# Split-run storage for the moving matmul operands: the `y` blocks, the `rhs` ring and the `y1_out` items, with their writers and the PE reads

A Trainium2 kernel in raw Bass, reviewed for correctness before it was run.

## The reference

~~~python
import numpy as np
import jax
import jax.numpy as jnp
def _softmax(x, axis=-1):
    return jax.nn.softmax(x, axis=axis)
def _gelu(x):
    return jax.nn.gelu(x, approximate=True)
def _silu(x):
    return jax.nn.silu(x)
def _sigmoid(x):
    return jax.nn.sigmoid(x)
def _layernorm(x, axis=-1, eps=1e-05):
    m = jnp.mean(x, axis=axis, keepdims=True)
    v = jnp.var(x, axis=axis, keepdims=True)
    return (x - m) / jnp.sqrt(v + eps)
def _scatter_add(tgt, idx, src, axis=0):
    return tgt.at[idx].add(src)
def _segment_sum(src, seg, n):
    return jax.ops.segment_sum(src, seg, n)
kernel_name = 'mk_adaln_ffn_d1_seqx_r4_7f282e'
def setup_inputs(seed: int=0):
    np.random.seed(seed)
    _w = jnp.asarray
    def _rec_inputs():
        import jax
        import jax.numpy as jnp
        _rk = jax.random.key(seed)
        x = -7.109e-05 + 0.9999 * jax.random.normal(jax.random.fold_in(_rk, 1), (32, 64, 1024), jnp.float32)
        _lenS = 64 - jax.random.randint(jax.random.fold_in(_rk, 7), (32,), 0, max(1, 64 // 4) + 1, jnp.int32)
        _lenS2 = 64 - jax.random.randint(jax.random.fold_in(_rk, 8), (32,), 0, max(1, 64 // 4) + 1, jnp.int32)
        itok_B_0_15 = jax.random.randint(jax.random.fold_in(_rk, 11), (32,), 0, 16, jnp.int32)
        return (x, itok_B_0_15)
    x, itok_B_0_15 = _rec_inputs()
    def _L0_cond_setup():
        import jax, jax.numpy as jnp
        import numpy as np
        B, C, T = (64, 64, 1024)
        S, D = (16, 64)
        key = jax.random.key(seed)
        k1, k2, k3 = jax.random.split(key, 3)
        x = jax.random.normal(k1, (B, C, T), dtype=jnp.float32)
        condition = jax.random.randint(k2, (B,), 0, S, dtype=jnp.int64)
        bound = float(np.sqrt(6.0 / C))
        weights = jax.random.uniform(k3, (S, C, D), dtype=jnp.float32, minval=-bound, maxval=bound)
        return {'x': x, 'condition': condition, 'weights': weights}
    _L0_cond_all = _L0_cond_setup()
    _L0_cond_in = {k: v for k, v in _L0_cond_all.items() if k in ('weights',)}
    del _L0_cond_all
    def _L0_ffn_setup():
        import jax, jax.numpy as jnp
        import numpy as np
        B, S, D, F = (4, 512, 1024, 4096)
        key = jax.random.key(seed)
        k = jax.random.split(key, 5)
        scale_in = 1.0 / np.sqrt(D)
        scale_out = 1.0 / np.sqrt(F)
        return {'input': jax.random.normal(k[0], (B, S, D), dtype=jnp.float32), 'inter_w': jax.random.normal(k[1], (D, F), dtype=jnp.float32) * scale_in, 'inter_b': jax.random.normal(k[2], (F,), dtype=jnp.float32) * 0.02, 'output_w': jax.random.normal(k[3], (F, D), dtype=jnp.float32) * scale_out, 'output_b': jax.random.normal(k[4], (D,), dtype=jnp.float32) * 0.02}
    _L0_ffn_all = _L0_ffn_setup()
    _L0_ffn_in = {k: v for k, v in _L0_ffn_all.items() if k in ('inter_w', 'inter_b', 'output_w', 'output_b')}
    del _L0_ffn_all
    return {'x': x, 'itok_B_0_15': itok_B_0_15, 'L0_cond_weights': _L0_cond_in['weights'], 'L0_ffn_inter_w': _L0_ffn_in['inter_w'], 'L0_ffn_inter_b': _L0_ffn_in['inter_b'], 'L0_ffn_output_w': _L0_ffn_in['output_w'], 'L0_ffn_output_b': _L0_ffn_in['output_b']}
def reference(x, itok_B_0_15, L0_cond_weights, L0_ffn_inter_w, L0_ffn_inter_b, L0_ffn_output_w, L0_ffn_output_b):
    import jax
    import jax.numpy as jnp
    def _L0_cond_ref(x, condition, weights):
        import jax, jax.numpy as jnp
        import numpy as np
        B, C, T = (64, 64, 1024)
        S, D = (16, 64)
        W = weights[condition]
        return jnp.einsum('bct,bcd->bdt', x, W)
    def _L0_ffn_ref(input, inter_w, inter_b, output_w, output_b):
        import jax, jax.numpy as jnp
        import numpy as np
        B, S, D, F = (4, 512, 1024, 4096)
        h = jax.nn.gelu(jnp.einsum('bsd,df->bsf', input, inter_w) + inter_b, approximate=True)
        out = jnp.einsum('bsf,fd->bsd', h, output_w) + output_b
        return out
    x = x + _L0_ffn_ref(_L0_cond_ref(x, itok_B_0_15, L0_cond_weights), L0_ffn_inter_w, L0_ffn_inter_b, L0_ffn_output_w, L0_ffn_output_b)
    return x
_drawn_inputs = setup_inputs
def setup_inputs(seed=0):
    import zlib
    import numpy as np
    out = dict(_drawn_inputs(seed))
    spreads = {}
    factors = {'L0_ffn_inter_b': 5.585, 'L0_ffn_output_b': 3.976}
    for name, (base, spread) in spreads.items():
        noise = np.random.default_rng([zlib.crc32(name.encode()), seed]).standard_normal(out[name].shape)
        drawn = base * np.exp(spread * noise) if base else spread * noise
        out[name] = jnp.asarray(drawn.astype(out[name].dtype))
    for name, factor in factors.items():
        out[name] = (out[name] * factor).astype(out[name].dtype)
    return out
~~~

## The kernel before

This version passed the check below.

Parts that the change does not touch are left out, as marked.

~~~python
from contextlib import ExitStack
import concourse.bass as bass
from concourse import mybir
F32 = mybir.dt.float32
F32R = mybir.dt.float32r
I32 = mybir.dt.int32
ALU = mybir.AluOpType
ACT = mybir.ActivationFunctionType
P = 128
BANK = 512
KIB = 1024
BASE = 1152
PRODUCTS = 7
FRESH = (0, 1, 5)
ROLE = (0, 1, 0, 1, 0, 1, 0)
RANK = 26
TARGETS = ((("10", 1),), (("01", 1),), (("30", -1),), (("00", 1), ("30", 1)), (("00", -1),),
           (("31", 1),), (("30", 1), ("31", 1)), (("21", -1),), (("01", -1),), (("31", -1),),
           (("20", -1), ("30", -1), ("31", -1)), (("30", -1),), (("10", 1), ("31", 1)), (), (("00", -1),), (("20", -1),),
           (("00", 1), ("01", 1), ("10", -1), ("11", -1)), (("01", -1), ("11", 1)), (("10", 1), ("11", 1)), (("21", 1),),
           (("20", 1),), (("00", -1), ("30", -1)), (("11", -1), ("21", 1)), (("11", -1), ("21", 1)), (("10", -1),),
           (("21", -1),))
FRESH2 = (0, 1, 6, 7, 8, 10, 17, 18, 19, 20, 21, 25)
P_PART = (0, 1, 15, 16, 4, None, 3, None, 5, None, 6, 7, None, None, 8, 6, 9, 10, 11, 12, None, 2, 13, 12, 14, 13)
Q_PART = (None, None, None, None, None, 0, None, 1, None, 2, 3, 4, 3, 5, None, 6, None, 3, 7, 8, 7, None, 7, None, None, 9)
P_PARTS, Q_PARTS = 17, 10
SUM_0 = (15, 16, 4)
SUM_2 = (3,)
BUFFER = (0, 1, 0, 0, 3, 0, 2, 0, 1, 2, 0, 6, 5, 2, 1, 4, 3, 0, 2, 5, 0, 3, 0, 2, 1, 0)
MIX = {2: 0, 3: 1, 6: 2, 5: 3, 7: 4, 9: 5, 10: 6, 11: 7, 13: 8, 17: 9, 14: 10, 18: 11, 20: 12, 21: 13, 22: 14, 23: 15, 24: 16, 25: 17}
# ... lines 31 to 33 left out
def build(nc, x, itok, cond_w, w1, b1, w2, b2, out):
    B, C, D = x.shape
    SETS = cond_w.shape[0]
    F = w1.shape[1]
    PER = P // C
    PASSES = 2
    TILES = B // PER // PASSES
    KB = D // P
    KH = KB // 2
    GROUP = 512
    NG = F // GROUP
    GROUPS = PASSES * NG
    CHUNKS = 2 * PRODUCTS
    S1STEPS = GROUPS * CHUNKS
    KS = NG
    RING = 3
    WARM = 11
    HRING = 5
    PAIRS = RANK * KS // 2
    TB = 4
    NPART = 10
# ... lines 55 to 60 left out
    p_mem = nc.dram_tensor("p_mem", [P_PARTS, NG // 2, P, 2, BANK], F32, kind="Internal").ap()
    q_mem = nc.dram_tensor("q_mem", [Q_PARTS, NG // 2, P, 2, BANK], F32, kind="Internal").ap()
    y_raw_mem = nc.dram_tensor("y_raw_mem", [KH, P, 4, BANK], F32, kind="Internal").ap()
    y_mem = nc.dram_tensor("y_mem", [PRODUCTS, P, 2, KH, BANK], F32, kind="Internal").ap()
    with ExitStack() as ctx:
        def at(name, kib, shape, dt=F32):
            return nc.alloc_sbuf_tensor_at(name, [P, *shape], dt, offset=BASE + int(kib * KIB))
        def sem(name):
            return ctx.enter_context(nc.semaphore(name))
        w2_buf = [at(f"w2_buf{i}", k, [KS, BANK]) for i, k in enumerate((0, 16, 32, 48, 96, 128, 200))]
        OUT = {b: at(f"out{b}", k, [TB, BANK]) for b, k in
# ... lines 72 to 90 left out
        y1_in = at("y1_in", 184, [4, BANK])
        y1_out = [at(f"y1_out{i}", 192 + 4 * i, [2, BANK], F32R) for i in range(2)]
        cond_all = at("cond_all", 204, [SETS, C])[0:C]
        wdiag = at("wdiag", 208, [PASSES * TILES, P])
# ... lines 95 to 99 left out
        ps = ctx.enter_context(nc.psum_tensor("ps", [P, 8, BANK], F32))
# ... lines 101 to 130 left out
        tile_done = sem("tile_done")
        kept_act = sem("kept_act")
        y1_taken = sem("y1_taken")
        y_hi = sem("y_hi")
# ... lines 135 to 139 left out
        c11_gelu, c12_gelu, c21_gelu, c22_gelu = (sem(f"{n}_gelu") for n in ("c11", "c12", "c21", "c22"))
        y1_hi = sem("y1_hi")
        b1_ready = sem("b1_ready")
        kept_dve = sem("kept_dve")
        y_t = sem("y_t")
        y_split = sem("y_split")
        lhs_lo = sem("lhs_lo")
        rhs_lo = sem("rhs_lo")
        c11_added, c12_added, c22_added = (sem(f"{n}_added") for n in ("c11", "c12", "c22"))
        part_made = [sem(f"part_made{i}") for i in range(NPART)]
        part_begun = sem("part_begun")
        mixed = sem("mixed")
        acc_added = sem("acc_added")
        y1_t = sem("y1_t")
        y1_split = sem("y1_split")
        block = ctx.enter_context(nc.Block())
        def blk(b):
            return slice(b * P, (b + 1) * P)
        def step1(n, c):
            return n * CHUNKS + c
        def step2(t, q=0):
            return S1STEPS + t * KS + q
        def rhs_n(t, q=0):
            return t * KS + q
        def bank1(n, role, p):
            return 4 * (n % 2) + 2 * role + p
        def bank2(t, tb):
            return 4 * (t % 2) + tb
        def w1_part(n, c):
            i, p = divmod(c, 2)
            raw = w1_raw[n % 2]
            lo, hi = slice(p * P, (p + 1) * P), slice((2 + p) * P, (3 + p) * P)
            return (raw[:, 0:KH, lo], s1_w[:, :, lo], s2_w[:, :, lo], s4_w[:, :, lo],
                    raw[:, 0:KH, hi], raw[:, KH:KB, lo], raw[:, KH:KB, hi])[i]
        def split1(s, part):
            return lhs[s % RING][:, part, :].rearrange("p (k f) -> p k f", k=KH)
        def w2_part(t, q):
            return w2_buf[BUFFER[t]][:, q, :]
        def h_part(t, q):
            return h_raw[(t * KS + q) // 2 % HRING][:, q % 2, :]
        def summed(n):
            return P_PART[2 * n // KS] is not None and Q_PART[2 * n // KS] is not None
        def sums(n):
            return sum(summed(i) for i in range(n % HRING, n + 1, HRING))
        def blocks(n):
            return (c11, c12, c22, c21) if n < NG - 1 else (g11, g12, g22, g21)
        def kept(k, n):
            first, second = {4: (32, 16), 7: (16, 0), 8: (32, 0)}.get(k, (16, 16))
            return first * min(n, NG) + second * max(n - NG, 0)
        def wait_kept(engine, k, n):
            if n > NG and k == 8:
# ... lines 191 to 193 left out
            elif n > 0:
                engine.wait_ge(part_kept[k], kept(k, n))
        def y1_item(n, c):
            slot = 6 * (n - 1) + c // 2 - 1
            kb, i = divmod(slot, PRODUCTS + 2)
            return kb * PRODUCTS + i - 2 if 0 < n < NG - 1 and c in range(2, CHUNKS, 2) and i >= 2 else None
        ALL_ACT, ALL_DVE = 10, 6
        BEHIND = (1, 1, 3, 3, 5, 5, 7, 9)
        def which(engine, i):
            return engine.value_load(itok_sb[0:1, i:i + 1], min_val=0, max_val=SETS - 1)
        def pick(i, number):
            j, s = divmod(i, PER)
            rows = slice(s * C, (s + 1) * C)
            return wdiag[rows, j:j + 1, rows], cond_all[:, bass.ds(number, 1), :]
        def out_of(dram, b):
            i, n = int(b[0]), int(b[1])
            return dram[i // 2, :, TB * (i % 2):TB * (i % 2 + 1), n * BANK:(n + 1) * BANK]
        ENDS = (slice(0, BANK // 2), slice(BANK // 2, BANK))
        LAST = RANK - 1
        ADDED = adds(LAST - 1)
        @block.sync
        def _(sp):
            def load_w1(n):
# ... lines 217 to 219 left out
                for k in range(2):
# ... lines 221 to 224 left out
                    sp.dma_start(w1_raw[i][:, k * KH:(k + 1) * KH, cols],
                                 w1_v[:, k * KH:(k + 1) * KH, g * GROUP + cols.start:g * GROUP + cols.stop]).then_inc(w1_in[i][k], 16)
            def keep(mem, i, n, tile, done):
                g = n % NG
# ... lines 229 to 261 left out
            def keep_second(n, c):
# ... lines 263 to 276 left out
                if c == 5:
                    keep_part(q_mem, 2, n, 5)
                    keep_part(q_mem, 8, n, 6)
                    keep_part(q_mem, 6, n, 4)
            def keep_y1(item):
                kb, i = divmod(item, PRODUCTS)
                sp.wait_ge(y1_split, item + 1)
                sp.dma_start(y_mem[i][:, :, kb, :], y1_out[item % 2][:].bitcast(F32)).then_inc(y1_kept[item % 2], 16)
                if i == PRODUCTS - 1 and kb + 1 < KH:
                    sp.dma_start(y1_in[:], y_raw_mem[kb + 1]).then_inc(y1_back, 16)
            def load_y(i):
                if i == 0:
# ... lines 289 to 324 left out
            for n in range(GROUPS):
                for c in range(CHUNKS):
# ... lines 327 to 332 left out
                    if (n, c) == (1, 2):
                        for i in range(2):
                            sp.wait_ge(y1_staged[i], 32 * TB)
                        sp.dma_start(y1_in[:], y_raw_mem[0]).then_inc(y1_back, 16)
                    if y1_item(n, c) is not None:
                        keep_y1(y1_item(n, c))
# ... lines 339 to 440 left out
            for tb in range(TB):
                sp.wait_ge(acc_added, ADDED + 2 + tb)
                cols = slice(0, BANK) if tb < TB - 1 else ENDS[0]
                sp.dma_start(out_of(out_tok, "21")[:, tb, cols], OUT["21"][:, tb, cols]).then_inc(out_done, 16)
            sp.wait_ge(out_done, 16 * (7 + TB))
            sp.wait_ge(out_ended, 16)
        @block.gpsimd
        def _(pool):
# ... lines 449 to 453 left out
            for i in range(0, TILES * PER, 3):
                to, of = pick(i, which(pool, i) if i > 0 else number)
                nc.gpsimd.tensor_copy(to, of).then_inc(picked[0], 1)
            pool.wait_ge(picked[0], 6)
            def picks1(first_j, end_j):
                for i in range((TILES + first_j) * PER, (TILES + end_j) * PER):
                    to, of = pick(i, which(pool, i))
                    nc.gpsimd.tensor_copy(to, of).then_inc(picked1, 1)
                pool.wait_ge(picked1, end_j * PER)
            def sum_part(i, n, k, done):
                g = n % NG
                pool.dma_start(p_mem[i, g // 2, :, g % 2, :], part[k][:], accum_op=ALU.add).then_inc(done, 16)
            def sum_0(n):
                if n == NG:
# ... lines 468 to 507 left out
            def add_b2(b):
# ... lines 509 to 513 left out
                for tb in range(TB):
                    pool.dma_start(OUT[b][:, tb, :], b2[cols].partition_broadcast(P), accum_op=ALU.add).then_inc(b2_in[b], 16)
            def add_second(n):
                t, u = divmod(n, KS // 2)
# ... lines 518 to 524 left out
            for n in range(PAIRS):
                if n == 60:
                    add_b2("11")
                if summed(n):
                    add_second(n)
        @block.tensor
        def _(pe):
            def cond(n):
                for j in range(n * TB, (n + 1) * TB):
# ... lines 534 to 536 left out
                    for kb in range(KB):
                        if j < 2 and kb == KH:
                            pe.wait_ge(x0_in[j], 16)
                        if j == TB:
                            pe.wait_ge(kept_dve if kb % 2 else kept_act, kb // 2 + 1)
                        last = nc.tensor.matmul(ps[:, kb, blk(j - n * TB)], x0[:, j, blk(kb)], wdiag[:, j, :],
                                                start=True, stop=True)
                        if j == n * TB + TB - 1:
                            last.then_inc(cond_done, 1)
            def cond1(j):
                pe.wait_ge(x1_in[j], 16)
                pe.wait_ge(picked1, PER * (j + 1))
                if j < 2:
                    pe.wait_ge(kept_act, ALL_ACT)
                    pe.wait_ge(kept_dve, ALL_DVE)
                else:
                    pe.wait_ge(y1_taken, 2 * (j - 1))
                for kb in range(KB):
                    last = nc.tensor.matmul(ps[:, 4 + 2 * (j % 2) + kb // KH, blk(kb % KH)], x1[j][:, blk(kb)],
                                            wdiag[:, TILES + j, :], start=True, stop=True)
                    if kb % KH == KH - 1:
                        last.then_inc(cond1_done, 1)
            def first(n, c):
                i, p = divmod(c, 2)
                s = step1(n, c)
                bank = bank1(n, ROLE[i], p)
                if i == 0 and n >= 2:
                    pe.wait_ge(c21_gelu, 2 * (n - 2) + p + 1)
                elif i == 0 and n == 0:
                    pe.wait_ge(kept_dve if p else kept_act, KH + 1)
                elif i == 0:
                    pe.wait_ge(y1_taken, 2 * TILES)
                if i == 1 and n == 0:
                    pe.wait_ge(kept_dve if p else kept_act, KH + 2)
                if i == 1 and n >= 2:
                    pe.wait_ge(c11_added, 2 * (n - 2) + p + 1)
# ... lines 573 to 575 left out
                    pe.wait_ge(p5_copied, 2 * n + p + 1)
                if i == 4:
                    pe.wait_ge(s2_copied, 2 * n + p + 1)
                if i == 5:
                    pe.wait_ge(c12_added, 2 * n + p + 1)
                if i == 6:
                    pe.wait_ge(c22_added, 2 * n + p + 1)
                if n == NG and p == 0:
                    pe.wait_ge(y_in[i], 16)
                pe.wait_ge(lhs_lo, s + 1)
                hi, lo = split1(s, 0), split1(s, 1)
                for k in range(KH):
                    if (n, p) == (0, 0) and k % 2 == 0:
                        pe.wait_ge(y_split, 2 * i + k // 2 + 1)
                    for u, (w, part) in enumerate(((hi, 0), (hi, 1), (lo, 0))):
                        last = nc.tensor.matmul(ps[:, bank, :], w[:, k, :], y[i][:, part, k, :],
                                                start=(i in FRESH and k == 0 and u == 0),
                                                stop=(k == KH - 1 and u == 2), skip_group_check=True)
                last.then_inc(step_done, 1)
            def second(t, q):
                s, r = step2(t, q), rhs_n(t, q) % RING
                pe.wait_ge(lhs_lo, s + 1)
                pe.wait_ge(rhs_lo, rhs_n(t, q) + 1)
                for tb in range(TB):
                    if q == 0 and t >= 2 and tb % 2 == 0:
                        pe.wait_ge(acc_added, adds(t - 3) + (tb // 2 + 1) * len(TARGETS[t - 2]))
                    if q == 0 and t < 2 and tb == 0:
                        pe.wait_ge(c21_gelu, 2 * (GROUPS - 1 + t))
                        pe.wait_ge(c11_added, 2 * (GROUPS - 1 + t))
                    for u, (a, w) in enumerate(((0, 0), (0, 1), (1, 0))):
                        last = nc.tensor.matmul(ps[:, bank2(t, tb), :], lhs[s % RING][:, a, blk(tb)], rhs[r][:, w, :],
                                                start=(t in FRESH2 and q == 0 and u == 0),
                                                stop=(q == KS - 1 and u == 2), skip_group_check=True)
                last.then_inc(step_done, 1)
            def last_two():
                t, q = LAST, KS - 2
                s, r = step2(t, q), rhs_n(t, q)
                pe.wait_ge(lhs_lo, s + 2)
                pe.wait_ge(rhs_lo, r + 2)
                for tb in range(TB):
                    if tb == TB - 1:
                        pe.wait_ge(acc_added, ADDED + 1)
                    for e, cols in enumerate(ENDS if tb == TB - 1 else (slice(0, BANK),)):
                        bank = bank2(t - e, tb)
                        for i in range(2):
                            for u, (a, w) in enumerate(((0, 0), (0, 1), (1, 0))):
                                last = nc.tensor.matmul(ps[:, bank, cols], lhs[(s + i) % RING][:, a, blk(tb)],
                                                        rhs[(r + i) % RING][:, w, cols],
                                                        start=(e == 1 and i == 0 and u == 0),
                                                        stop=(i == 1 and u == 2), skip_group_check=True)
                        last.then_inc(tile_done, 1)
            pe.wait_ge(ones_made, 1)
            for i in range(WARM):
                nc.tensor.matmul(ps[:, i % 2, 0:P], ones[:, 0:P], ones[:, P:2 * P], start=True, stop=True)
            pe.wait_ge(wdiag_zero, 2)
            for n in range(2):
                cond(n)
            for n in range(GROUPS):
                for c in range(CHUNKS):
                    first(n, c)
                    if n == 0:
                        for j in range(TILES):
                            if BEHIND[j] == c:
                                cond1(j)
            for t in range(RANK):
                for q in range(KS if t < LAST else KS - 2):
                    second(t, q)
            last_two()
        @block.scalar
        def _(act):
            def y_keep(n):
                for kb in ((0, 2, 4, 6), (0, 2, 4, 5, 6, 7))[n]:
                    act.wait_ge(cond_done, n * KB + kb + 1)
                    to = ((b11, b12), (b21, b22))[kb // KH][n]
                    nc.scalar.activation(to[:, kb % KH, :], ps[:, kb, :], ACT.Copy).then_inc(kept_act, 1)
            def y1_take(j):
                for k in range(2):
                    act.wait_ge(cond1_done, 2 * j + k + 1)
                    if j >= 2 and k == 0:
                        act.wait_ge(y1_staged[j % 2], 32 * (j // 2))
                    nc.scalar.activation(y1_stage[j % 2][:, k * KH:(k + 1) * KH, :].rearrange("p k t -> p (k t)"),
                                         ps[:, 4 + 2 * (j % 2) + k, :], ACT.Copy).then_inc(y1_taken, 1)
            def y_high(i):
                for u in range(2):
                    if i in (0, 3, 5):
                        act.wait_ge(kept_act, {0: u + 1, 3: ALL_ACT, 5: ALL_ACT}[i])
                        act.wait_ge(kept_dve, {0: u + 1, 3: ALL_DVE, 5: ALL_DVE}[i])
                    else:
                        act.wait_ge(y_t, 2 * (0, 1, 2, 0, 3, 0, 4)[i] + u - 1)
                    whole = (b11, t1_y, t2_y, b22, t3_y, b21, t4_y)[i]
                    half = slice(2 * u, 2 * u + 2)
                    nc.scalar.activation(y[i][:, 0, half, :], whole[:, half, :], ACT.Copy).then_inc(y_hi, 1)
            def high1(n, c):
                i, p = divmod(c, 2)
                s = step1(n, c)
                if s >= RING:
                    act.wait_ge(step_done, s - RING + 1)
                if i == 0 and n == 0:
                    act.wait_ge(a11_in, 16)
                elif i in (0, 5, 6):
                    act.wait_ge(w1_in[n % 2][i != 0], 16 * (n // 2 + 1))
                else:
                    act.wait_ge(s_made[(None, 0, 1, 3, 2)[i]], n + 1)
                nc.scalar.activation(split1(s, 0), w1_part(n, c), ACT.Copy).then_inc(lhs_hi, 1)
            def copy1(n, c, p, to, copied):
                act.wait_ge(step_done, step1(n, c) + 1)
                nc.scalar.activation(to[:, p, :], ps[:, bank1(n, ROLE[c // 2], p), :], ACT.Copy).then_inc(copied, 1)
            def gelu(n, m, p, to, of, made):
                col = 4 * (n % NG) + 2 * m + p
                nc.scalar.activation(to[:, p, :], of, ACT.Gelu_apprx_tanh, bias=b1_col[:, col:col + 1]).then_inc(made, 1)
            def gelu_c11(n, p):
                act.wait_ge(c11_added, 2 * n + p + 1)
# ... lines 688 to 693 left out
            def gelu_c21(n, p):
                act.wait_ge(step_done, step1(n, 12 + p) + 1)
                if 0 < n and p == 0:
                    act.wait_ge(part_made[7], n)
                    act.wait_ge(c21_kept, 16 * min(n, NG))
                gelu(n, 1, p, blocks(n)[3], ps[:, bank1(n, 0, p), :], c21_gelu)
            def negate(n, k, of, of_made):
                act.wait_ge(of_made, 2 * n + 2 if k == 8 or n >= NG else 2 * n + 1)
                wait_kept(act, k, n)
                nc.scalar.activation(part[k][:], of, ACT.Copy, scale=-1.0).then_inc(part_made[k], 1)
            def trail(n, c):
                if c == 0:
# ... lines 706 to 752 left out
                        act.wait_ge(c22_kept, 16 * NG)
                    if n > NG:
                        act.wait_ge(g22_kept, 16 * (n - NG))
                    gelu(n, 1, p, blocks(n)[2], c22[:, p, :], c22_gelu)
            def high2(t, q):
                s, r, n = step2(t, q), rhs_n(t, q) % RING, rhs_n(t, q) // 2
                act.wait_ge(step_done, s - RING + 1)
                act.wait_ge(h_in[n % HRING], 16 * (n // HRING + 1))
                if summed(n):
                    act.wait_ge(h_sum[n % HRING], 16 * sums(n))
                nc.scalar.activation(lhs[s % RING][:, 0, :], h_part(t, q), ACT.Copy).then_inc(lhs_hi, 1)
                if t in MIX:
                    act.wait_ge(mixed, 4 * MIX[t] + q // 2 + 1)
                elif q == 0:
                    act.wait_ge(w2_in[BUFFER[t]], {0: 16, 1: 16, 4: 16, 8: 32, 12: 16, 15: 32, 16: 32, 19: 16}[t])
                nc.scalar.activation(rhs[r][:, 0, :], w2_part(t, q), ACT.Copy).then_inc(rhs_hi, 1)
            def y1_high(kb, i):
                item = kb * PRODUCTS + i
                if i == 0:
                    act.wait_ge(y1_back, 16 * (kb + 1))
                if i in (1, 2, 4, 6):
                    act.wait_ge(y1_t, 4 * kb + {1: 1, 2: 2, 4: 3, 6: 4}[i])
                if item >= 2:
                    act.wait_ge(y1_kept[item % 2], 16 * (item // 2))
                nc.scalar.activation(y1_out[item % 2][:, 0, :], y1_in[:, (0, 0, 0, 3, 1, 2, 2)[i], :], ACT.Copy).then_inc(y1_hi, 1)
            act.dma_start(cond_all[:, SETS // 2:SETS], cond_sets[:, SETS // 2:SETS]).then_inc(cond_in, 16)
            act.dma_start(itok_sb[0:1], itok.rearrange("(o b) -> o b", o=1)).then_inc(itok_in, 16)
            act.dma_start(b1_rows[0:F // P], b1.rearrange("(a p) -> a p", p=P)).then_inc(b1_in, 16)
            act.wait_ge(ones_made, 1)
            nc.scalar.activation(table_ahead[:, 0:1], ones[:, 0:1], ACT.Gelu_apprx_tanh)
            act.wait_ge(itok_in, 16)
            number = which(act, 1)
            act.wait_ge(cond_in, 32)
            for i in range(1, TILES * PER, 3):
                to, of = pick(i, which(act, i) if i > 1 else number)
                nc.scalar.activation(to, of, ACT.Copy).then_inc(picked[1], 1)
            y_keep(0)
            y_high(0)
            high1(0, 0)
            high1(0, 1)
# ... lines 793 to 810 left out
                    if y1_item(n, c) is not None:
                        y1_high(*divmod(y1_item(n, c), PRODUCTS))
            for t in range(RANK):
                for q in range(KS):
                    high2(t, q)
                    if t == 0:
                        trail(GROUPS - 1, q)
            act.wait_ge(acc_added, ADDED + TB + 2)
            act.dma_start(out_of(out_tok, "21")[:, TB - 1, ENDS[1]], OUT["21"][:, TB - 1, ENDS[1]]).then_inc(out_ended, 16)
        @block.vector
        def _(dve):
            def y_keep(n):
                for kb in ((1, 3, 5, 7), (1, 3))[n]:
                    dve.wait_ge(cond_done, n * KB + kb + 1)
                    to = ((b11, b12), (b21, b22))[kb // KH][n]
                    nc.vector.tensor_copy(to[:, kb % KH, :], ps[:, kb, :]).then_inc(kept_dve, 1)
            def y_low(i):
                whole = (b11, t1_y, t2_y, b22, t3_y, b21, t4_y)[i]
                for u in range(2):
                    dve.wait_ge(y_hi, 2 * i + u + 1)
                    half = slice(2 * u, 2 * u + 2)
                    nc.vector.tensor_tensor(y[i][:, 1, half, :], whole[:, half, :], y[i][:, 0, half, :].bitcast(F32),
                                            ALU.subtract).then_inc(y_split, 1)
            def t1_sum(u):
                dve.wait_ge(kept_act, KH + 1 + u)
                dve.wait_ge(kept_dve, KH + 1 + u)
                half = slice(2 * u, 2 * u + 2)
                nc.vector.tensor_tensor(t1_y[:, half], b12[:, half], b11[:, half], ALU.subtract).then_inc(y_t, 1)
            def y_sum(to, a, b):
                for u in range(2):
                    half = slice(2 * u, 2 * u + 2)
                    nc.vector.tensor_tensor(to[:, half], a[:, half], b[:, half], ALU.subtract).then_inc(y_t, 1)
            def low1(n, c):
                s = step1(n, c)
                dve.wait_ge(lhs_hi, s + 1)
                nc.vector.tensor_tensor(split1(s, 1), w1_part(n, c), split1(s, 0).bitcast(F32),
                                        ALU.subtract).then_inc(lhs_lo, 1)
            def add1(n, c, p, tile, added):
                dve.wait_ge(step_done, step1(n, c) + 1)
                bank = bank1(n, ROLE[c // 2], p)
                nc.vector.tensor_tensor(tile[:, p, :], ps[:, bank, :], tile[:, p, :], ALU.add).then_inc(added, 1)
            def add_c11(n, p):
                dve.wait_ge(s1_copied, 2 * n + p + 1)
                add1(n, 10 + p, p, c11, c11_added)
            def begin(k, n, a, b, op):
                wait_kept(dve, k, n)
                nc.vector.tensor_tensor(part[k][:], a, b, op).then_inc(part_begun, 1)
            def combine(k, n, a, b, op):
                wait_kept(dve, k, n)
                nc.vector.tensor_tensor(part[k][:], a, b, op).then_inc(part_made[k], 1)
            def trail_first(n, c):
                q11, q12, q22, q21 = blocks(n)
# ... lines 863 to 872 left out
                if c == 2:
                    dve.wait_ge(c11_gelu, 2 * n + 1)
                    dve.wait_ge(part_begun, 2 * n + 2)
                    combine(2, n, part[2][:], h00, ALU.add)
                    combine(3, n, part[1][:], h00, ALU.add)
                if c == 3:
                    dve.wait_ge(c21_gelu, 2 * n + 1)
                    combine(5, n, h02, h12, ALU.add)
                    dve.wait_ge(part_made[3], n + 1)
                    combine(1, n, part[1][:], h02, ALU.subtract)
                    dve.wait_ge(part_made[0], n + 1)
                    dve.wait_ge(part_made[9], n + 1)
                    combine(4, n, part[9][:], part[0][:], ALU.subtract)
                if c == 4:
                    dve.wait_ge(c21_gelu, 2 * n + 2)
                    dve.wait_ge(part_made[8], n + 1)
                    combine(6, n, part[8][:], h03, ALU.subtract)
                    combine(7, n, part[3][:], h03, ALU.subtract)
            def trail_second(n, c):
                h20, h21, h22, h23 = g11[:, 0, :], g11[:, 1, :], g21[:, 0, :], g21[:, 1, :]
# ... lines 893 to 902 left out
                if c == 3:
# ... lines 904 to 906 left out
                    dve.wait_ge(part_made[3], n + 1)
                    begin(4, n, part[3][:], h22, ALU.subtract)
                if c == 4:
                    dve.wait_ge(part_made[2], n + 1)
                    combine(5, n, part[2][:], h30, ALU.add)
                    combine(6, n, h22, part[2][:], ALU.subtract)
                    dve.wait_ge(part_begun, 2 * NG + n - NG + 1)
                    combine(4, n, part[4][:], h32, ALU.add)
                if c == 5:
                    dve.wait_ge(part_made[5], n + 1)
                    combine(7, n, part[5][:], h31, ALU.add)
            def within(n, c):
                if c in (9, 10):
                    p = c - 9
                    dve.wait_ge(s2_copied, 2 * n + p + 1)
                    add1(n, 6 + p, p, c12, c12_added)
                if c in (11, 12):
                    p = c - 11
                    dve.wait_ge(p5_copied, 2 * n + p + 1)
                    add1(n, 8 + p, p, c22, c22_added)
                if c == 13:
                    add_c11(n, 0)
            def low2(t, q):
                s, r = step2(t, q), rhs_n(t, q) % RING
                dve.wait_ge(lhs_hi, s + 1)
                nc.vector.tensor_tensor(lhs[s % RING][:, 1, :], h_part(t, q), lhs[s % RING][:, 0, :].bitcast(F32),
                                        ALU.subtract).then_inc(lhs_lo, 1)
                dve.wait_ge(rhs_hi, rhs_n(t, q) + 1)
                nc.vector.tensor_tensor(rhs[r][:, 1, :], w2_part(t, q), rhs[r][:, 0, :].bitcast(F32),
                                        ALU.subtract).then_inc(rhs_lo, 1)
            def add2(t, i):
                u, k = divmod(i, len(TARGETS[t]))
                b, sign = TARGETS[t][k]
                dve.wait_ge(step_done, step2(t, KS))
                fresh = b not in (name for v in range(t) for name, _ in TARGETS[v])
                if fresh and b in B2_LATER:
                    dve.wait_ge(x_in[b], 16)
                elif t == B2_LATER.get(b) or fresh:
                    dve.wait_ge(b2_in[b], 16 * TB)
                to, of = OUT[b][:, 2 * u:2 * u + 2, :], ps[:, bank2(t, 2 * u):bank2(t, 2 * u) + 2, :]
                if sign > 0:
                    nc.vector.tensor_tensor(to, of, to, ALU.add).then_inc(acc_added, 1)
                else:
                    nc.vector.tensor_tensor(to, to, of, ALU.subtract).then_inc(acc_added, 1)
            def mix(t, u, to, a, b, op):
                pair = slice(2 * u, 2 * u + 2)
                dve.wait_ge(mixed, 4 * MIX[t] + u)
                nc.vector.tensor_tensor(w2_buf[to][:, pair], w2_buf[a][:, pair], w2_buf[b][:, pair], op).then_inc(mixed, 1)
            def mix_w2(w, u):
                if w == 0:
# ... lines 957 to 1003 left out
                if (w, i) in ((11, 6), (11, 7), (12, 2), (12, 3)):
                    mix(13, (w - 11) * 2 + i % 2, 2, 2, 0, ALU.add)
                if i >= 4:
                    mix_w2(w, i - 4)
            def y1_sum(kb, n):
                to, a, b = ((0, 1, 0), (0, 3, 0), (1, 3, 1), (2, 2, 0))[n]
                if n == 0:
                    dve.wait_ge(y1_back, 16 * (kb + 1))
                if n in (1, 3):
                    dve.wait_ge(y1_t, 4 * kb + (1 if n == 1 else 3))
                nc.vector.tensor_tensor(y1_in[:, to, :], y1_in[:, a, :], y1_in[:, b, :], ALU.subtract).then_inc(y1_t, 1)
            def y1_low(kb, i):
                item = kb * PRODUCTS + i
                dve.wait_ge(y1_hi, item + 1)
                o = y1_out[item % 2]
                nc.vector.tensor_tensor(o[:, 1, :], y1_in[:, (0, 0, 0, 3, 1, 2, 2)[i], :], o[:, 0, :].bitcast(F32),
                                        ALU.subtract).then_inc(y1_split, 1)
            nc.vector.memset(ones[:], 1.0).then_inc(ones_made, 1)
            dve.wait_ge(itok_in, 16)
            number = which(dve, 2)
            dve.wait_ge(cond_in, 32)
            for i in range(2, TILES * PER, 3):
                to, of = pick(i, which(dve, i) if i > 2 else number)
                nc.vector.tensor_copy(to, of).then_inc(picked[2], 1)
            dve.wait_ge(b1_in, 16)
            for k in range(P // 32):
                rows = slice(32 * k, 32 * (k + 1))
                nc.vector.transpose(b1_col[rows, :], b1_rows[0:F // P, rows]).then_inc(b1_ready, 1)
            y_keep(0)
            y_low(0)
            low1(0, 0)
# ... lines 1035 to 1039 left out
            for n in range(GROUPS):
                for c in range(CHUNKS):
                    if n > 0 or c >= 2:
                        low1(n, c)
                    if n == 0:
                        if c == 3:
                            dve.wait_ge(kept_act, ALL_ACT)
                            dve.wait_ge(y_t, 2)
                            y_sum(t2_y, b22, t1_y)
# ... lines 1049 to 1076 left out
            dve.wait_ge(step_done, step2(LAST, KS - 2))
            nc.vector.tensor_tensor(last_block[:, TB - 1, ENDS[1]], last_block[:, TB - 1, ENDS[1]],
                                    ps[:, bank2(LAST, TB - 1), ENDS[1]], ALU.subtract).then_inc(acc_added, 1)
            for tb in range(TB - 1):
                dve.wait_ge(tile_done, tb + 1)
                nc.vector.tensor_tensor(last_block[:, tb, :], last_block[:, tb, :], ps[:, bank2(LAST, tb), :],
                                        ALU.subtract).then_inc(acc_added, 1)
            for e, cols in enumerate(ENDS):
                dve.wait_ge(tile_done, TB + e)
                nc.vector.tensor_tensor(last_block[:, TB - 1, cols], last_block[:, TB - 1, cols],
                                        ps[:, bank2(LAST - e, TB - 1), cols], ALU.subtract).then_inc(acc_added, 1)
_INS = ["x", "itok_B_0_15", "L0_cond_weights", "L0_ffn_inter_w", "L0_ffn_inter_b", "L0_ffn_output_w", "L0_ffn_output_b"]
def kernel(**inputs):
# ... lines 1090 to 1095 left out
    for name in _INS:
        a = _np.ascontiguousarray(inputs[name])
        arrays[f"in_{name}_dram"] = a
        args.append(nc.dram_tensor(f"in_{name}_dram", a.shape, _mybir.dt.from_np(a.dtype), kind="ExternalInput").ap())
    out = nc.dram_tensor("out_dram", arrays["in_x_dram"].shape, F32, kind="ExternalOutput").ap()
# ... lines 1101 to 1104 left out
~~~

## The change

The change stores every 512-column row of a moving operand as two 256-column runs, even columns first and odd columns second. The engines that produce those rows read their sources through `by_runs` and write through `runs`. The PE reads each row through `by_pairs`, which takes one element from each run in turn, so products still come out in natural column order. Semaphores, buffers and arithmetic are meant to stay as they were.

~~~diff
--- before.py
+++ after.py
@@ -152,8 +152,14 @@
         acc_added = sem("acc_added")
         y1_t = sem("y1_t")
         y1_split = sem("y1_split")
         block = ctx.enter_context(nc.Block())
+        def by_runs(columns):
+            return columns.rearrange("p (b a) -> p a b", a=2)
+        def runs(kept):
+            return kept.rearrange("p (a b) -> p a b", a=2)
+        def by_pairs(kept):
+            return kept.rearrange("p (a b) -> p b a", a=2)
         def blk(b):
             return slice(b * P, (b + 1) * P)
         def step1(n, c):
             return n * CHUNKS + c
@@ -587,9 +593,9 @@
                 for k in range(KH):
                     if (n, p) == (0, 0) and k % 2 == 0:
                         pe.wait_ge(y_split, 2 * i + k // 2 + 1)
                     for u, (w, part) in enumerate(((hi, 0), (hi, 1), (lo, 0))):
-                        last = nc.tensor.matmul(ps[:, bank, :], w[:, k, :], y[i][:, part, k, :],
+                        last = nc.tensor.matmul(ps[:, bank, :], w[:, k, :], by_pairs(y[i][:, part, k, :]),
                                                 start=(i in FRESH and k == 0 and u == 0),
                                                 stop=(k == KH - 1 and u == 2), skip_group_check=True)
                 last.then_inc(step_done, 1)
             def second(t, q):
@@ -602,9 +608,9 @@
                     if q == 0 and t < 2 and tb == 0:
                         pe.wait_ge(c21_gelu, 2 * (GROUPS - 1 + t))
                         pe.wait_ge(c11_added, 2 * (GROUPS - 1 + t))
                     for u, (a, w) in enumerate(((0, 0), (0, 1), (1, 0))):
-                        last = nc.tensor.matmul(ps[:, bank2(t, tb), :], lhs[s % RING][:, a, blk(tb)], rhs[r][:, w, :],
+                        last = nc.tensor.matmul(ps[:, bank2(t, tb), :], lhs[s % RING][:, a, blk(tb)], by_pairs(rhs[r][:, w, :]),
                                                 start=(t in FRESH2 and q == 0 and u == 0),
                                                 stop=(q == KS - 1 and u == 2), skip_group_check=True)
                 last.then_inc(step_done, 1)
             def last_two():
@@ -619,9 +625,9 @@
                         bank = bank2(t - e, tb)
                         for i in range(2):
                             for u, (a, w) in enumerate(((0, 0), (0, 1), (1, 0))):
                                 last = nc.tensor.matmul(ps[:, bank, cols], lhs[(s + i) % RING][:, a, blk(tb)],
-                                                        rhs[(r + i) % RING][:, w, cols],
+                                                        by_pairs(rhs[(r + i) % RING][:, w, :])[:, cols.start // 2:cols.stop // 2, :],
                                                         start=(e == 1 and i == 0 and u == 0),
                                                         stop=(i == 1 and u == 2), skip_group_check=True)
                         last.then_inc(tile_done, 1)
             pe.wait_ge(ones_made, 1)
@@ -646,9 +652,9 @@
             def y_keep(n):
                 for kb in ((0, 2, 4, 6), (0, 2, 4, 5, 6, 7))[n]:
                     act.wait_ge(cond_done, n * KB + kb + 1)
                     to = ((b11, b12), (b21, b22))[kb // KH][n]
-                    nc.scalar.activation(to[:, kb % KH, :], ps[:, kb, :], ACT.Copy).then_inc(kept_act, 1)
+                    nc.scalar.activation(runs(to[:, kb % KH, :]), by_runs(ps[:, kb, :]), ACT.Copy).then_inc(kept_act, 1)
             def y1_take(j):
                 for k in range(2):
                     act.wait_ge(cond1_done, 2 * j + k + 1)
                     if j >= 2 and k == 0:
@@ -764,18 +770,18 @@
                 if t in MIX:
                     act.wait_ge(mixed, 4 * MIX[t] + q // 2 + 1)
                 elif q == 0:
                     act.wait_ge(w2_in[BUFFER[t]], {0: 16, 1: 16, 4: 16, 8: 32, 12: 16, 15: 32, 16: 32, 19: 16}[t])
-                nc.scalar.activation(rhs[r][:, 0, :], w2_part(t, q), ACT.Copy).then_inc(rhs_hi, 1)
+                nc.scalar.activation(runs(rhs[r][:, 0, :]), by_runs(w2_part(t, q)), ACT.Copy).then_inc(rhs_hi, 1)
             def y1_high(kb, i):
                 item = kb * PRODUCTS + i
                 if i == 0:
                     act.wait_ge(y1_back, 16 * (kb + 1))
                 if i in (1, 2, 4, 6):
                     act.wait_ge(y1_t, 4 * kb + {1: 1, 2: 2, 4: 3, 6: 4}[i])
                 if item >= 2:
                     act.wait_ge(y1_kept[item % 2], 16 * (item // 2))
-                nc.scalar.activation(y1_out[item % 2][:, 0, :], y1_in[:, (0, 0, 0, 3, 1, 2, 2)[i], :], ACT.Copy).then_inc(y1_hi, 1)
+                nc.scalar.activation(runs(y1_out[item % 2][:, 0, :]), by_runs(y1_in[:, (0, 0, 0, 3, 1, 2, 2)[i], :]), ACT.Copy).then_inc(y1_hi, 1)
             act.dma_start(cond_all[:, SETS // 2:SETS], cond_sets[:, SETS // 2:SETS]).then_inc(cond_in, 16)
             act.dma_start(itok_sb[0:1], itok.rearrange("(o b) -> o b", o=1)).then_inc(itok_in, 16)
             act.dma_start(b1_rows[0:F // P], b1.rearrange("(a p) -> a p", p=P)).then_inc(b1_in, 16)
             act.wait_ge(ones_made, 1)
@@ -822,9 +828,9 @@
             def y_keep(n):
                 for kb in ((1, 3, 5, 7), (1, 3))[n]:
                     dve.wait_ge(cond_done, n * KB + kb + 1)
                     to = ((b11, b12), (b21, b22))[kb // KH][n]
-                    nc.vector.tensor_copy(to[:, kb % KH, :], ps[:, kb, :]).then_inc(kept_dve, 1)
+                    nc.vector.tensor_copy(runs(to[:, kb % KH, :]), by_runs(ps[:, kb, :])).then_inc(kept_dve, 1)
             def y_low(i):
                 whole = (b11, t1_y, t2_y, b22, t3_y, b21, t4_y)[i]
                 for u in range(2):
                     dve.wait_ge(y_hi, 2 * i + u + 1)
@@ -931,9 +937,9 @@
                 dve.wait_ge(lhs_hi, s + 1)
                 nc.vector.tensor_tensor(lhs[s % RING][:, 1, :], h_part(t, q), lhs[s % RING][:, 0, :].bitcast(F32),
                                         ALU.subtract).then_inc(lhs_lo, 1)
                 dve.wait_ge(rhs_hi, rhs_n(t, q) + 1)
-                nc.vector.tensor_tensor(rhs[r][:, 1, :], w2_part(t, q), rhs[r][:, 0, :].bitcast(F32),
+                nc.vector.tensor_tensor(runs(rhs[r][:, 1, :]), by_runs(w2_part(t, q)), runs(rhs[r][:, 0, :]).bitcast(F32),
                                         ALU.subtract).then_inc(rhs_lo, 1)
             def add2(t, i):
                 u, k = divmod(i, len(TARGETS[t]))
                 b, sign = TARGETS[t][k]
@@ -1015,9 +1021,9 @@
             def y1_low(kb, i):
                 item = kb * PRODUCTS + i
                 dve.wait_ge(y1_hi, item + 1)
                 o = y1_out[item % 2]
-                nc.vector.tensor_tensor(o[:, 1, :], y1_in[:, (0, 0, 0, 3, 1, 2, 2)[i], :], o[:, 0, :].bitcast(F32),
+                nc.vector.tensor_tensor(runs(o[:, 1, :]), by_runs(y1_in[:, (0, 0, 0, 3, 1, 2, 2)[i], :]), runs(o[:, 0, :]).bitcast(F32),
                                         ALU.subtract).then_inc(y1_split, 1)
             nc.vector.memset(ones[:], 1.0).then_inc(ones_made, 1)
             dve.wait_ge(itok_in, 16)
             number = which(dve, 2)
~~~

## The check

The check is the build for the chip, then a run in the instruction-level simulator with its race detector on. The run must end, and the outputs must be finite and agree with the reference within bounds. The ways it can end:

A. it passes
B. a data race: two accesses to the same memory (SBUF, PSUM or DRAM) that nothing orders, a PSUM bank conflict among them
C. a semaphore race: a wait that different increments can meet, or an increment or clear that is not ordered with a wait and can change what the wait sees
D. deadlock or hang: instructions wait on each other for ever, whether the build finds the cycle, the simulator stops, or the run times out
E. NaN or inf turns up in an output or on the way
F. wrong values: finite, but they differ from the reference by more than the check allows
G. a read of memory that was never written or still holds another tile's data, or an access out of bounds
H. the build refuses the kernel: no space, an operand or instruction that the hardware rules do not allow, or a check of the builder such as low-precision accumulation
I. the chip stops the program with an error

## The review, before the run

**The permutation.** `by_runs` turns `(b a)` into `a b` with a=2, so it visits source column 2b+a. `runs` places that element at 256a+b. `by_pairs` visits b outer and a inner at address 256a+b, which is column 2b+a again. Stored address 257 therefore holds column 3, and the PE reads it as its fourth column. The round trip is the identity, provided every writer of a moving operand permutes and nothing else reads those bytes as natural order.

**`y`, first pass.**
- Both `y_keep` functions (ACT and DVE) now write b11, b12, b21 and b22 permuted. Together they cover all eight `kb` for n=0 (0,2,4,6 and 1,3,5,7) and for n=1 (0,2,4,5,6,7 and 1,3).
- `t1_sum` and `y_sum` subtract one permuted block from another at equal addresses.
- `y_high` and `y_low` copy and subtract at equal addresses, with `half` cutting the k axis and not the columns. They need no change.

**`y`, second pass.**
- `y1_take`, `y_raw_mem`, `y1_in` and `y1_sum` remain natural.
- The permutation enters once, in `y1_high` and `y1_low`, both into `y1_out`. `keep_y1` copies that to `y_mem`, from which pass two takes its `y`.
- `y1_item` gives 6 slots for each n from 1 to 6. That is 36 slots, 9 per kb, of which 7 are items, so 28 items all pass through the two changed functions. No second permutation is visible.

**`rhs`.** `high2` writes the high half through `runs`. `low2` reads `w2_part` through `by_runs` and the high half through `runs`, so the subtraction pairs equal columns. The readers are `second` and `last_two`, both changed. `mix` works on `w2_buf`, which stays natural.

**`last_two`.** `by_pairs(...)[:, cols.start // 2:cols.stop // 2, :]` selects pairs. For `ENDS[0]` that is pairs 0 to 127, columns 0 to 255. For `ENDS[1]` it is pairs 128 to 255, columns 256 to 511. The full slice gives 256 pairs. Element counts equal those of `ps[:, bank, cols]`. Slicing the stored row with `cols` would have been wrong, and the code avoids that.

**Outputs and stationary side.** PSUM outputs keep contiguous patterns in natural order. The GELU tiles, the partial sums in DRAM, the stationary `lhs` and the final columns never see the permutation.

**Ordering.** No wait or increment changes. The `rhs` ring is still guarded by `act.wait_ge(step_done, s - RING + 1)`, `rhs_hi` and `rhs_lo`. `y1_out` is still guarded by `y1_kept` and `y1_split`. Each new pattern covers exactly the 512 elements the old one covered, so no new overlap or unwritten byte appears. PSUM banks and `start` flags are untouched.

**Shapes and operand rules.**
- The activation and vector operands are all [128, 2, 256], and the `bitcast` on `runs(...)` keeps the element size.
- The moving operand becomes [128, 256, 2] with steps 1 and 256. The step fits 16 bits, and the two free dimensions are few.
- The output stays [128, 512], so the build must compare element counts rather than dimension lists.
- The operand is float32r with an innermost count of 2 and step 256. A rule requiring unit step on the moving side would refuse it. Nothing in the code or the Trainium skill's TensorE page states one. The count is even, the total stays at 512, and the output is still unit step.
- The partition dimension stays at dim 0, as the Trainium skill's SBUF page requires.

**Numerics.** The same high and low values are multiplied in the same k order, so results should match the earlier version. Strided PSUM and SBUF reads may cost time but not accuracy.

The least trusted place is `by_pairs(y[i][:, part, k, :])` as a matmul operand against a two-dimensional output, because acceptance by the builder is the only thing not settled by the visible lines. The next is a reader of `b11` or `y` in the omitted code, but the visible uses are all consistent.

Chances: A 75%, B 2%, C 1%, D 1%, E 1%, F 6%, G 1%, H 12%, I 1%.

Forecast: A

## The result

The version failed with a data race.

~~~text
RaceCondition: Single-core race (core 0)
WRITE(y1_in_121) without proper synchronization with prior op READ(y1_in_121) which is DVE instruction #76, but this WRITE is only synchronized with DVE instructions through #71.
Prior Instruction I-10976 : DVE TensorTensor wait:S[y1_hi]>=1 out=[dt.float32r@y1_out0_122_set+512:[[1024, 128], [1, 512]]] in=[dt.float32@y1_in_121_set:[[2048, 128], [1, 2], [2, 256]], dt.float32@y1_out0_122_set:[[1024, 128], [1, 512]]] op=AluOpType.subtract  update:S[y1_split]++1
Current Instruction I-10980 : DVE TensorTensor wait:S[y1_back]>=16 out=[dt.float32@y1_in_121_set:[[2048, 128], [1, 512]]] in=[dt.float32@y1_in_121_set+512:[[2048, 128], [1, 512]], dt.float32@y1_in_121_set:[[2048, 128], [1, 512]]] op=AluOpType.subtract  update:S[y1_t]++1
~~~

## The repair

A later version passed the same check. Against the failing version:

~~~diff
--- before.py
+++ after.py
@@ -1011,18 +1011,20 @@
                     mix(13, (w - 11) * 2 + i % 2, 2, 2, 0, ALU.add)
                 if i >= 4:
                     mix_w2(w, i - 4)
             def y1_sum(kb, n):
                 to, a, b = ((0, 1, 0), (0, 3, 0), (1, 3, 1), (2, 2, 0))[n]
                 if n == 0:
                     dve.wait_ge(y1_back, 16 * (kb + 1))
                 if n in (1, 3):
                     dve.wait_ge(y1_t, 4 * kb + (1 if n == 1 else 3))
+                if n in (0, 1, 3):
+                    dve.wait_ge(y1_split, kb * PRODUCTS + (1, 2, 0, 6)[n])
                 nc.vector.tensor_tensor(y1_in[:, to, :], y1_in[:, a, :], y1_in[:, b, :], ALU.subtract).then_inc(y1_t, 1)
             def y1_low(kb, i):
                 item = kb * PRODUCTS + i
                 dve.wait_ge(y1_hi, item + 1)
                 o = y1_out[item % 2]
                 nc.vector.tensor_tensor(runs(o[:, 1, :]), by_runs(y1_in[:, (0, 0, 0, 3, 1, 2, 2)[i], :]), runs(o[:, 0, :]).bitcast(F32),
                                         ALU.subtract).then_inc(y1_split, 1)
             nc.vector.memset(ones[:], 1.0).then_inc(ones_made, 1)
             dve.wait_ge(itok_in, 16)
~~~

## Why

**The two instructions.** The earlier one waits for `y1_hi` to reach 1 and writes `y1_out0`. In `y1_low` the wait is `dve.wait_ge(y1_hi, item + 1)`, so this is item 0, `y1_low(0, 0)`. It reads `y1_in` index 0, the first entry of `(0, 0, 0, 3, 1, 2, 2)`.

The later one waits for `y1_back` to reach 16 and updates `y1_t`. That is `y1_sum(0, 0)`. Its entry `(0, 1, 0)` subtracts index 0 from index 1 and writes index 0. The write lands on the 512 floats that item 0 has just read.

**What orders them.** Both run on DVE. The only wait in `y1_sum(0, 0)` is `dve.wait_ge(y1_back, 16 * (kb + 1))`. That value comes from the load of `y1_in` and was already required before item 0, so it says nothing about the completion of item 0's read. The read's own completion increments `y1_split`, and `y1_sum` never waits on it. Hence the message: the read is DVE instruction #76, while the write is synchronized only through #71.

**Why the change exposes it.** The version before had the same missing wait and passed the check. On this pair the diff alters only `y1_low`'s access patterns. Through `by_runs` the read becomes `[[2048, 128], [1, 2], [2, 256]]`, while the write stays `[1, 512]`.

Before, read and write both reached column j at position j. Now even column j is read at position j/2 and odd column j at 256 + (j - 1)/2. Column 1 is read at position 256 but written at position 1. The detector did not report this pair while both walked the bytes in the same order, and reported it once the orders differed. Its exact rule is not printed.

**The repair.** The lines that count are `if n in (0, 1, 3):` and `dve.wait_ge(y1_split, kb * PRODUCTS + (1, 2, 0, 6)[n])`. Each value is the number of items whose low half must be finished before the sum may overwrite:
- n=0 writes index 0, last read by item 0, so it waits for 1 within the kb.
- n=1 writes index 0, last read by item 1, so it waits for 2.
- n=3 writes index 2, last read by item 5, so it waits for 6.
- n=2 writes index 1. Item 4 is the only item that reads index 1, and it wants the value after this sum. No wait is needed, and the 0 in the tuple is never used.

`y1_split` is incremented by the reading instruction itself, so the wait is a real completion edge and not merely a change that quiets the check. In the printed code only `y1_low` on DVE increments `y1_split`, so each wait can be met only if the items it counts come earlier on DVE. The DVE call sites are among the lines left out; the passing run shows that the waits are met. The repair has no unrelated lines, and it keeps the split-run layout. The build accepted that layout, and the passing run gave correct values with it.

**Other rewritten DVE reads.** `low2` now reads `w2_buf` in split order too, and `mix` overwrites those buffers. The later version changed nothing there and passed.

**Not settled.** The run stopped at the first pair, so whether n=1 and n=3 would also have been reported was not run. Which instruction #71 is, and through which semaphore the detector derived it, is not shown.

## On a chip

Nothing shown settles whether the chip would go wrong. The Trainium skill's page "VectorE: DVE Perf Modes" measures stale data for a same-engine read after a write without a semaphore, but gives no measurement for a write after an earlier instruction's read. If DVE finishes one instruction's reads before the next instruction's writes begin, only the checker objects.

## The review in hindsight

The step that went wrong is under Ordering: "Each new pattern covers exactly the 512 elements the old one covered, so no new overlap or unwritten byte appears." It took equal coverage to mean equal ordering, and did not ask whether any pair had passed without a wait. Under Ordering the review named the guards of `y1_out`, `y1_kept` and `y1_split`, but checked none for `y1_in`, whose reads in `y1_high` and `y1_low` had just been rewritten. It had named `y1_in` and `y1_sum` only as keeping the natural layout.

The printed code was enough to find the unguarded pair, though not to know the detector's rule. `y1_sum` writes `to` in `(0, 0, 1, 2)`, and `y1_low` reads `(0, 0, 0, 3, 1, 2, 2)`. Index 0 must hold three values in turn for items 0, 1 and 2, so two sums must overwrite it just after a `y1_low` has read it. `y1_sum` waits on `y1_back` and `y1_t` only, never on `y1_split`. That leaves a write after a read with no semaphore, on the side whose element order changed.

The review put its least trust in the matmul operand and 12% on a build refusal; the data race had 2%. The permutation algebra and the slicing in `last_two` were right, as the later passing run shows.

## What to carry to other kernels

When a change alters only the order in which an instruction walks its operand, list again every buffer that operand touches, including those it only reads. Find the next writer of each one. A same-engine write after a read that passed without a semaphore can be reported as a race once the read's pattern changes. Give such a pair a wait on the reader's own completion semaphore.
